# A change to a kernel

A Trainium2 kernel in raw Bass. Each change is traced through the code before it is run; then its result is given, and at the end why.

## The inputs

From the reference program:

~~~python
kernel_name = 'mk_flamingo_gated_d2_seqx_r4_57d6a2'
~~~

The reference program's inputs, by name, type and shape:

~~~text
x: float32 [8, 512, 512]
ctx_2048: float32 [8, 64, 512]
mask_BxS2_bk0: bool [8, 64]
g_xattn: float32 [2]
g_ffn: float32 [2]
L0_xattn_Wq: float32 [512, 512]
L0_xattn_Wg: float32 [512, 512]
L0_xattn_bg: float32 [512]
L0_xattn_Wkv: float32 [1024, 512]
L0_xattn_Wo: float32 [512, 512]
L0_ffn_proj1: float32 [2048, 512]
L0_ffn_proj1_bias: float32 [2048]
L0_ffn_proj2: float32 [512, 2048]
L0_ffn_proj2_bias: float32 [512]
L0_ffn_gate_w: float32 [512, 8]
L1_ffn_gate_weight: float32 [32, 512]
L1_ffn_gate_up_proj: float32 [32, 384, 512]
L1_ffn_down_proj: float32 [32, 512, 192]
L1_ffn_merge_groups: int32 [32]
L1_ffn_dominant_experts: int32 [8]
~~~

## The kernel

This version passes the check below. Parts that the changes do not touch are left out, as marked.

~~~python
import concourse.bass as bass
import concourse.mybir as mybir
F32 = mybir.dt.float32
F16 = mybir.dt.float16
I32 = mybir.dt.int32
U32 = mybir.dt.uint32
U8 = mybir.dt.uint8
ALU = mybir.AluOpType
ACT = mybir.ActivationFunctionType
AX = mybir.AxisListType
P = 128
NB, TOK, D = 8, 512, 512
NT = TOK // P
NC = D // P
CTX = 64
HEADS, HD = 16, 32
HPT = P // HD
HID = 2048
NH = HID // P
NE, NG, INTER, TOPK = 32, 8, 192, 8
GR = NG * INTER
NR = GR // P
Y_SCALE = 1024.0
W_TOP = 2.0 ** 14
A_TOP = 2.0 ** 15
P_SCALE = 2.0 ** 14
EXP_BITS = 0x7F800000
TINY = 2.0 ** -100
NORM2 = 516.0
class Signal:
    def __init__(self, sem):
        self.sem, self.n = sem, 0
class Queue:
    def __init__(self):
        self.steps = []
    def __call__(self, fn, sig=None, after=(), inc=1):
        self.steps.append((flat(after), fn, sig, inc))
        if sig is None:
            return None
        sig.n += inc
        return (sig, sig.n)
    def play(self, eng):
        seen = {}
        for waits, fn, sig, inc in self.steps:
            for s, v in waits:
                if seen.get(s, 0) < v:
                    eng.wait_ge(s.sem, v)
                    seen[s] = v
            ins = fn(eng)
            if sig is not None:
                ins.then_inc(sig.sem, inc)
def flat(events):
    if events is None:
        return []
    if isinstance(events, tuple) and len(events) == 2 and isinstance(events[0], Signal):
        return [events]
    return [e for x in events for e in flat(x)]
class Slot:
    def __init__(self, ap):
        self.ap, self.ready, self.free = ap, [], []
def build(nc, x_in, ctx_in, mask_in, gx_in, gf_in, wq, wg, bg, wkv, wo, w1, b1, w2, b2,
          gw, gup, dnp, mg, dom, xa, xb, out, stack):
    def sem(name):
        return Signal(stack.enter_context(nc.semaphore(name)))
    PE, ACTQ, DVE, POOL, SP = (Queue() for _ in range(5))
    KB = 256
    arena = stack.enter_context(nc.sbuf_tensor("arena", [P, 207 * KB], F32))
    def at(kb, words, dt=F32, parts=P):
        o = int(round(kb * KB))
        v = arena[0:parts, o:o + words]
        return v if dt == F32 else v.bitcast(dt)
    def pair(kb, k, n):
        w = k * n // 2
        r = "p (k n) -> p k n"
        return (at(kb, w, F16).rearrange(r, k=k),
                at(kb + w / KB, w, F16).rearrange(r, k=k))
# ... lines 77 to 87 left out
    macth_s = [Slot(pair(18 + 2 * i, 1, TOK)) for i in range(3)]
    wqT, wgT, woT = pair(64, NC, D), pair(72, NC, D), pair(80, NC, D)
    kvs = at(88, NB * NC * 132).rearrange("p (b j n) -> p b j n", b=NB, j=NC)
    gateT, upT = pair(64, NC, GR), pair(88, NC, GR)
# ... lines 92 to 97 left out
    yT_slots = [Slot(pair(152, NC, TOK)), Slot(pair(160, NC, TOK))]
    yn_s = [Slot(at(168 + 2 * i, D)) for i in range(2)]
    h_s = [Slot(at(172 + 2 * i, TOK)) for i in range(2)]
    hh_s = [Slot(pair(176 + 2 * i, 1, TOK)) for i in range(3)]
    stg = [Slot(at(182 + 2 * i, D)) for i in range(4)]
    top = [190.0]
    def small(words, dt=F32):
        o = top[0]
        top[0] += (words + 7) // 8 * 8 / KB
        assert top[0] <= 207
        return at(o, words, dt)
    ident = small(P)
    ident16 = small(P // 2, F16)
    att_s = [Slot(at(106 + 2 * i, D)) for i in range(3)] + [Slot(small(D))]
    bmask = at(63, 132)
    ones = at(62, INTER)
    masku = at(61, NB * CTX // 4, U8)
    gb2 = att_s[3].ap
    maskf = small(NB * CTX)
    chi = small(D // 2, F16)
    clo = small(D // 2, F16)
    junk = chi
    craw = at(182, D)
    cT = [at(184 + i / 2, NC * CTX // 2, F16).rearrange("p (c s) -> p c s", c=NC) for i in range(2)]
    sco = at(185, NT * CTX).rearrange("p (t s) -> p t s", t=NT)
    pcat = at(186, NT * P // 2, F16).rearrange("p (t s) -> p t s", t=NT)
    pT = at(187, TOK // 2, F16)
    wTs = [at(188 + i, TOK // 2, F16) for i in range(2)]
    prob = at(185, NT * NE).rearrange("p (t s) -> p t s", t=NT)
    prep = at(185.5, NT * NE).rearrange("p (t s) -> p t s", t=NT)
    wcat = small(NT * P // 2, F16).rearrange("p (t s) -> p t s", t=NT)
    onehot = small(GR // 2, F16)
    invg = small(NE)
    diag = small(NE)
    bgT, b1T = small(NC), small(NH)
    invq, invgt, inv1, invga, invup, invgw = (small(n) for n in (NC, NC, NH, NR, NR, 1))
    wmax = small(64)
    wpow = small(64)
    wrec = small(64)
    wsq = small(64)
    wbnd = small(64)
    gains = small(4)
    tanhg = small(4)
    stats = small(NT * 6).rearrange("p (t s) -> p t s", t=NT)
    mv = small(NT * 2).rearrange("p (t s) -> p t s", t=NT)
    vs, rs, nhalf = small(NT), small(NT), small(NT)
    onesP = small(P)
    halfm = small(2)
    msum = small(NB)
    mneg = small(CTX)
    r4 = [small(NT) for _ in range(6)]
    top8 = small(NT * 8).rearrange("p (t s) -> p t s", t=NT)
    sc = {k: small(1) for k in
          ("mo", "m2", "md", "mc", "mv", "b1", "bg", "bu", "so", "s2", "sd", "sc", "to", "t1", "td",
           "kd", "c_o", "c_2", "c_d", "u0", "u1", "u2")}
    mgi = small(1, I32)
    mgf = small(1)
    domt = small(NG, I32)
    bank = [Slot(stack.enter_context(nc.psum_tensor(f"bank{i}", [P, 512], F32))) for i in range(8)]
    ring = {"banks": list(range(8)), "at": 0}
    def next_bank():
        b = bank[ring["banks"][ring["at"] % len(ring["banks"])]]
        ring["at"] += 1
        return b
    def block4(b):
        return b.ap[:, :].rearrange("p (c n) -> p c n", c=NC)
    s_const, s_constp = sem("s_const"), sem("s_constp")
    s_in = sem("s_in")
    s_xl = [sem(f"s_xl{i}") for i in range(5)]
    s_xs = [sem(f"s_xs{i}") for i in range(5)]
    s_stg = [sem(f"s_stg{i}") for i in range(4)]
    s_ctx, s_kvn = sem("s_ctx"), sem("s_kvn")
    s_craw, s_b2 = sem("s_craw"), sem("s_b2")
    d = {k: sem("dve_" + k) for k in ("c", "ln", "w", "q", "kv", "att", "h", "res", "soft", "route", "cx", "s")}
    a = {k: sem("act_" + k) for k in ("c", "ln", "w", "q", "g", "kv", "att", "h", "soft", "route", "cx")}
    g = {k: sem("pool_" + k) for k in ("ln", "w", "q", "s", "x")}
    p = {k: sem("pe_" + k) for k in ("ln", "w", "proj", "kv", "nd", "at", "out", "h", "soft", "route", "cx")}
    def pe_tr(outap, inap, idn, sig=None, after=()):
        return PE(lambda e: e.transpose(outap, inap, idn), sig, after)
    def pe_mm(outap, l, r, start, stop, sig=None, after=()):
        return PE(lambda e: e.matmul(outap, l, r, start=start, stop=stop), sig, after)
    def v_ts(o, i, s1, s2, op0, op1, sig, after=(), q=None):
        if s2 is None:
            return (q or DVE)(lambda e: e.tensor_scalar(o, i, s1, None, op0), sig, after)
        return (q or DVE)(lambda e: e.tensor_scalar(o, i, s1, s2, op0, op1), sig, after)
    def v_tt(o, i, j, op, sig, after=(), q=None):
        return (q or DVE)(lambda e: e.tensor_tensor(o, i, j, op), sig, after)
    def v_stt(o, i, s, j, op0, op1, sig, after=()):
        return DVE(lambda e: e.scalar_tensor_tensor(out=o, in0=i, scalar=s, in1=j, op0=op0, op1=op1), sig, after)
    def v_red(o, i, op, sig, after=(), absolute=False):
        return DVE(lambda e: e.tensor_reduce(o, i, AX.X, op, apply_absolute_value=absolute), sig, after)
    def v_rec(o, i, sig, after=()):
        return DVE(lambda e: e.reciprocal(o, i), sig, after)
    def v_cp(o, i, sig, after=()):
        return DVE(lambda e: e.tensor_copy(o, i), sig, after)
    def act(o, i, f, sig, after=(), bias=None, scale=1.0, accum=None):
        kw = {}
        if bias is not None:
            kw["bias"] = bias
        if accum is not None:
            kw["accum_out"] = accum
        return ACTQ(lambda e: e.activation(o, i, f, scale=scale, **kw), sig, after)
    def load(o, i, sig, after=(), slow=False):
        return SP(lambda e: e.dma_start(o, i, allow_slow_non_contiguous=slow), sig, after, 16)
    def memset(ap, v):
        return POOL(lambda e: e.memset(ap, v), s_constp)
    memset(ident, 0.0)
    for c in (bmask, onehot, wcat[:, :, :]):
        memset(c, 0.0)
    memset(clo, 0.0)
    memset(ones, 1.0)
    memset(halfm, 0.0)
    e_ms = memset(nhalf, -0.5)
    e_id = POOL(lambda e: e.affine_select(out=ident, in_=ident, compare_op=ALU.not_equal, fill=1.0, base=0,
                                          pattern=[[-1, P]], channel_multiplier=1), s_constp, [e_ms])
    e_cst = e_id
    for hh in range(HPT):
        q0 = slice(hh * HD, (hh + 1) * HD)
        e_cst = POOL(lambda e, q0=q0: e.memset(bmask[q0, q0], 1.0), s_constp, [e_cst])
        e_cst = POOL(lambda e, q0=q0, hh=hh: e.memset(bmask[q0, P + hh:P + hh + 1], 1.0), s_constp, [e_cst])
    e_cst = POOL(lambda e: e.memset(halfm[0:CTX, 0:1], 1.0), s_constp, [e_cst])
    e_cst = POOL(lambda e: e.memset(halfm[CTX:P, 1:2], 1.0), s_constp, [e_cst])
    e_ones = POOL(lambda e: e.memset(onesP, 1.0), s_constp, [e_cst])
    e_i16 = v_cp(ident16, ident, d["c"], [e_id])
    def load_x(slot, src, b, after=()):
        i = x_slots.index(slot)
        v = src[b].rearrange("(t p) n -> p t n", p=P)
        slot.ready = load(slot.ap[:, :, :], v, s_xl[i], [slot.free, after])
        slot.free = []
    def store_x(slot, dst, b):
        i = x_slots.index(slot)
        v = dst[b].rearrange("(t p) n -> p t n", p=P)
        e = SP(lambda e: e.dma_start(v, slot.ap[:, :, :]), s_xs[i], [slot.ready], 16)
        slot.free = [e]
        return e
    x0_ready = [None] * NT
    def ln_stats(x):
        ev = []
        for t in range(NT):
            e = DVE(lambda e, t=t: e.bn_stats(stats[:, t, :], x.ap[:, t, :]), d["ln"],
                    [x0_ready[t] or x.ready])
            ev.append(DVE(lambda e, t=t: e.bn_aggr(mv[:, t, :], stats[:, t, :]), d["ln"], [e]))
        e = v_ts(vs, mv[:, :, 1], 1e-5, Y_SCALE ** -2, ALU.add, ALU.mult, d["ln"], ev)
        return [e, POOL(lambda e: e.tensor_tensor(rs, vs, nhalf, ALU.pow), g["ln"], [e])]
    def ln_norm(x, t, est):
        yn = yn_s[t % 2]
        yn.ready = v_ts(yn.ap, x.ap[:, t, :], mv[:, t, 0:1], rs[:, t:t + 1], ALU.subtract, ALU.mult,
                        d["ln"], [est, yn.free])
    def ln_turn(yT, t):
        yn = yn_s[t % 2]
        e = yn.ready
        b = next_bank()
        for c in range(NC):
            e2 = pe_tr(block4(b)[:, c, :], yn.ap[:, c * P:(c + 1) * P], ident,
                       p["ln"] if c == NC - 1 else None, [e, b.free, e_id])
        yn.free = [e2]
        cols = slice(t * P, (t + 1) * P)
        hi, lo = yT.ap[0][:, :, cols], yT.ap[1][:, :, cols]
        e3 = act(hi, block4(b), ACT.Copy, a["ln"], [e2, yT.free])
        e4 = v_tt(lo, block4(b), hi, ALU.subtract, d["ln"], [e3, yT.free])
        b.free = [e3, e4]
        if t == 0:
            yT.ready = []
        yT.ready.append(e4)
    def ln_tasks(x, yT):
        st = {}
        def stage0():
            st["e"] = ln_stats(x)
        def step(t):
            if t > 1:
                ln_turn(yT, t - 2)
            if t < NT:
                ln_norm(x, t, st["e"])
        return [stage0] + [lambda t=t: step(t) for t in range(NT + 2)]
    groups = []
    col = [0]
    late = []
    def flush():
        due = late[:]
        late.clear()
        for f in due:
            f()
    def split_group(b, hi, lo, e, scale, then):
        src = block4(b)[:, :, 0:hi.shape[2]]
        if scale is not None:
            e, scale = [e, ev_scale[scale]], sc["s" + scale]
        e3 = act(hi, src, ACT.Copy, a["w"], [e], scale=1.0 if scale is None else scale)
        def rest():
            if scale is None:
                e4 = v_tt(lo, src, hi, ALU.subtract, d["w"], [e3])
            else:
                e4 = v_stt(lo, src, scale, hi, ALU.mult, ALU.subtract, d["w"], [e3])
            b.free = [e3, e4]
            then(e4)
        late.append(rest)
    def turn_group(slot):
        b = next_bank()
        for c in range(NC):
            e = pe_tr(block4(b)[:, c, :], slot.ap[:, c * P:(c + 1) * P], ident,
                      p["w"] if c == NC - 1 else None, [slot.ready, b.free, e_id])
        slot.free = [e]
        return b, e
    def stage_load(i, segs, zero=False):
        slot = stg[i % 4]
        ev = slot.free
        if zero:
            ev = [POOL(lambda e: e.memset(slot.ap, 0.0), g["w"], [slot.free])]
        for dst, src in segs(slot.ap):
            slot.ready = load(dst, src, s_stg[i % 4], ev)
        slot.free = []
    def row_groups(nt, segs, dst, inv, squares=None, zero=False, done=None):
        done = squares or done
        c0 = col[0]
        col[0] += nt
        assert col[0] <= 64
        for t in range(nt):
            k = slice(c0 + t, c0 + t + 1)
            def pre(i, t=t, k=k):
                slot = stg[i % 4]
                e = v_red(wmax[:, k], slot.ap, ALU.max, d["w"], [slot.ready], absolute=True)
                e = v_ts(wpow[:, k].bitcast(U32), wmax[:, k].bitcast(U32), EXP_BITS, None,
                         ALU.bitwise_and, None, d["w"], [e])
                e = v_ts(wpow[:, k], wpow[:, k], TINY, None, ALU.max, None, d["w"], [e])
                e = v_rec(wrec[:, k], wpow[:, k], d["w"], [e])
                v_ts(inv[:, t:t + 1], wpow[:, k], 1.0 / (W_TOP * Y_SCALE), None, ALU.mult, None, d["w"])
                e = v_ts(slot.ap, slot.ap, wrec[:, k], W_TOP, ALU.mult, ALU.mult, g["w"], [e], q=POOL)
                slot.ready = [e]
            def post(i, t=t, k=k):
                slot = stg[i % 4]
                b, e = turn_group(slot)
                sq = []
                if squares is not None:
                    sq = [act(junk, slot.ap, ACT.Square, a["w"], [slot.ready, (a["w"], a["w"].n)], accum=wsq[:, k])]
                slot.free = [e] + sq
                split_group(b, *dst(t), e, None, lambda e: done(e, sq) if t == nt - 1 and done is not None else None)
            groups.append([lambda i, t=t: stage_load(i, lambda s: segs(t, s), zero), pre, post])
    def max_groups(n, segs, name, more=None):
        c0 = col[0]
        col[0] += n
        assert col[0] <= 64
        for t in range(n):
            def pre(i, t=t):
                slot = stg[i % 4]
                e = v_red(wmax[:, c0 + t:c0 + t + 1], slot.ap, ALU.max, d["w"], [slot.ready], absolute=True)
                slot.free = [e]
                if t == n - 1:
                    e = v_red(sc["m" + name], wmax[:, c0:c0 + n], ALU.max, d["w"], [e])
                    e = all_max(sc["m" + name], [e])
                    def rest():
                        ev_scale[name] = pow2_scale(sc["s" + name], sc["m" + name], [e])
                        if more is not None:
                            more(ev_scale[name])
                    late.append(rest)
            groups.append([lambda i, t=t: stage_load(i, lambda s: segs(t, s)), pre, lambda i: None])
    def all_max(ap, after):
        return POOL(lambda e: e.partition_all_reduce(ap, ap, P, bass.bass_isa.ReduceOp.max), g["s"], [after])
    def pow2_scale(o, m, after):
        e = v_ts(sc["u0"].bitcast(U32), m.bitcast(U32), EXP_BITS, None, ALU.bitwise_and, None, d["s"], after)
        e = v_ts(sc["u0"], sc["u0"], TINY, None, ALU.max, None, d["s"], [e])
        e = v_rec(sc["u1"], sc["u0"], d["s"], [e])
        return v_ts(o, sc["u1"], W_TOP, None, ALU.mult, None, d["s"], [e])
    def col_groups(n, segs, dst, scale, done=None):
        for t in range(n):
            def post(i, t=t):
                slot = stg[i % 4]
                b, e = turn_group(slot)
                split_group(b, *dst(t), e, scale, lambda e: done(e) if t == n - 1 and done is not None else None)
            groups.append([lambda i, t=t: stage_load(i, lambda s: segs(t, s)), lambda i: None, post])
    pipe = {"load": 0, "pre": 0, "post": 0}
    def weights(n=1):
        for _ in range(n):
            flush()
            if pipe["post"] >= len(groups):
                return
            if pipe["pre"] < len(groups):
                while pipe["load"] < min(len(groups), pipe["post"] + 4):
                    groups[pipe["load"]][0](pipe["load"])
                    pipe["load"] += 1
                groups[pipe["pre"]][1](pipe["pre"])
                pipe["pre"] += 1
            if pipe["pre"] - pipe["post"] >= 3 or pipe["pre"] == len(groups):
                groups[pipe["post"]][2](pipe["post"])
                pipe["post"] += 1
                if pipe["load"] < min(len(groups), pipe["post"] + 4):
                    groups[pipe["load"]][0](pipe["load"])
                    pipe["load"] += 1
    def weights_until(n):
        while pipe["post"] < n:
            weights(1)
        while late:
            flush()
    def rows_of(w):
        return lambda t, s: [(s, w[t * P:(t + 1) * P, :])]
    def to_cols(wT):
        return lambda t: (wT[0][:, :, t * P:(t + 1) * P], wT[1][:, :, t * P:(t + 1) * P])
    def squares_bound(names, c0, n, inv, bias=None):
        k = slice(c0, c0 + n)
        def done(e, sq):
            e = v_ts(wbnd[:, k], inv[:, 0:n], Y_SCALE, None, ALU.mult, None, d["s"], [e, sq, s_last("w")])
            e = v_tt(wbnd[:, k], wbnd[:, k], wbnd[:, k], ALU.mult, d["s"], [e])
            e = v_tt(wbnd[:, k], wbnd[:, k], wsq[:, k], ALU.mult, d["s"], [e])
            e = v_ts(wbnd[:, k], wbnd[:, k], NORM2, TINY, ALU.mult, ALU.max, d["s"], [e])
            if bias is not None:
                e2 = v_tt(wsq[:, k], bias, bias, ALU.mult, d["s"], [e, e_small])
                e = v_tt(wbnd[:, k], wbnd[:, k], wsq[:, k], ALU.add, d["s"], [e2])
                e = v_ts(wbnd[:, k], wbnd[:, k], 2.0, None, ALU.mult, None, d["s"], [e])
            e = v_red(sc[names], wbnd[:, k], ALU.max, d["s"], [e])
            ev_bound[names] = all_max(sc[names], [e])
        return done
    ev_bound, ev_scale = {}, {}
    def s_last(k):
        return (d[k], d[k].n)
    def pow_half(o, i, after):
        return POOL(lambda e: e.tensor_tensor(o, i, nhalf[:, 0:1], ALU.pow), g["s"], [after, e_ms])
    row_groups(NC, rows_of(wq), to_cols(wqT), invq)
    row_groups(NC, rows_of(wg), to_cols(wgT), invgt)
    for t in range(NT):
        x0_ready[t] = load(x_slots[0].ap[:, t, :], x_in[0, t * P:(t + 1) * P, :], s_xl[t])
    x_slots[0].ready = list(x0_ready)
    while pipe["load"] < 4:
        groups[pipe["load"]][0](pipe["load"])
        pipe["load"] += 1
    bcast = lambda v: v.partition_broadcast(P)
    kvn = at(44, 8 * D).rearrange("p (r n) -> p r n", r=8)
    for i, f in enumerate(ln_tasks(x_slots[0], yT_slots[0])):
        f()
        weights()
        if i == 3:
            load(gains[:, 0:2], bcast(gx_in), s_in)
            load(gains[:, 2:4], bcast(gf_in), s_in)
            load(masku.bitcast(I32), bcast(mask_in.rearrange("b s -> (b s)")), s_in)
            load(bgT, bg.rearrange("(j p) -> p j", p=P), s_in, slow=True)
            load(b1T, b1.rearrange("(j p) -> p j", p=P), s_in, slow=True)
            load(mgi[0:NE, :], mg.rearrange("(e o) -> e o", o=1), s_in)
            load(mgi[NE:2 * NE, :], mg.rearrange("(e o) -> e o", o=1), s_in)
            e_small = load(domt[0:1, :], dom.rearrange("(o g) -> o g", o=1), s_in)
        if i == 4:
            e_kvn = load(kvn, wkv.rearrange("(r p) n -> p r n", p=P), s_kvn)
            e_ctx = load(ctxn, ctx_in.rearrange("b s n -> (b s) n").rearrange("(t p) n -> p t n", p=P), s_ctx)
    x0_ready[:] = [None] * NT
    weights_until(NC)
    e_tg = act(tanhg, gains, ACT.Tanh, a["c"], [e_small])
    e_mf = v_cp(maskf, masku, d["c"], [e_small])
    e_bg = v_ts(bgT, bgT, 0.5, None, ALU.mult, None, d["c"], [e_small])
    e_va = v_red(msum, maskf.rearrange("p (b s) -> p b s", b=NB), ALU.max, d["c"], [e_mf])
    e_mgf = v_cp(mgf[0:2 * NE, :], mgi[0:2 * NE, :], d["c"], [e_small])
    for gg in range(NG):
        e_oh = v_ts(onehot[0:2 * NE, gg * INTER:(gg + 1) * INTER], ones[0:2 * NE, :], mgf[0:2 * NE, :], float(gg),
                    ALU.mult, ALU.is_equal, d["c"], [e_mgf, e_cst])
    def project(wT, tiles, yT, sig, step=None):
        b = next_bank()
        n = 0
        for h, l in ((0, 0), (0, 1), (1, 0)):
            for c in range(NC):
                e = pe_mm(b.ap[:, :], wT[l][:, c, tiles * P:(tiles + 1) * P], yT.ap[h][:, c, :],
                          n == 0, n == 3 * NC - 1, sig if n == 3 * NC - 1 else None,
                          [yT.ready, b.free, w_ready[id(wT)]] if n == 0 else ())
                n += 1
        b.ready = [e]
        return b, e
    w_ready = {}
    def weights_done(wT):
        w_ready[id(wT)] = [(d["w"], d["w"].n), (a["w"], a["w"].n)]
    kv_ready = {}
    def make_kv():
        e_ws, e_cs = [[], []], [[], []]
        for r in range(8):
            b = next_bank()
            for c in range(NC):
                e = pe_tr(block4(b)[:, c, :], kvn[:, r, c * P:(c + 1) * P], ident,
                          p["kv"] if c == NC - 1 else None, [e_kvn, b.free])
            o = wkvT[:, :, r * P:(r + 1) * P]
            e_w = act(o, block4(b), ACT.Copy, a["kv"], [e]) if r % 2 else v_cp(o, block4(b), d["kv"], [e])
            b.free = [e_w]
            e_ws[r % 2] = e_w
        for t in range(4):
            b = next_bank()
            for c in range(NC):
                e = pe_tr(block4(b)[:, c, :], ctxn[:, t, c * P:(c + 1) * P], ident,
                          p["kv"] if c == NC - 1 else None, [e_ctx, b.free])
            o = ctxT[:, :, t * P:(t + 1) * P]
            e_c = act(o, block4(b), ACT.Copy, a["kv"], [e]) if t % 2 else v_cp(o, block4(b), d["kv"], [e])
            b.free = [e_c]
            e_cs[t % 2] = e_c
            weights()
        e = v_red(sc["mc"], ctxn.rearrange("p t n -> p (t n)"), ALU.max, d["kv"], [e_ctx], absolute=True)
        e = all_max(sc["mc"], [e])
        kv_ready["sc"] = pow2_scale(sc["sc"], sc["mc"], [e])
        prev, st = [[]], {}
        def keys_values(t):
            rows = slice(t * P, (t + 1) * P)
            bk, bv = next_bank(), next_bank()
            for half, b in ((0, bk), (1, bv)):
                for c in range(NC):
                    e = pe_mm(b.ap[:, :], ctxT[:, c, rows], wkvT[:, c, half * D:(half + 1) * D], c == 0, c == NC - 1,
                              p["kv"] if c == NC - 1 else None, [e_ws, e_cs, b.free] if c == 0 else ())
                b.ready = [e]
            return bk, bv
        def keys(t, banks):
# ... lines 497 to 506 left out
            e2 = v_red(wmax[:, 60 + t:61 + t], block4(bv).rearrange("p c n -> p (c n)"), ALU.max, d["kv"],
                       [bv.ready], absolute=True)
            bv.free = [e2]
            return [e_k, e]
        def summary(t, e_kv):
            for half in range(2):
                for jj in range(0, NC, 2):
                    b = next_bank()
                    for j in (jj, jj + 1):
                        e = pe_mm(b.ap[:, (j - jj) * 132:(j - jj + 1) * 132], phik[:, j * P:(j + 1) * P],
                                  vaug[half][:, j, :], True, True, p["kv"] if j != jj else None,
                                  [e_kv, b.free])
                    prev[0] = e
# ... lines 520 to 523 left out
        for t in range(4):
            projected = keys_values(t)
            if t > 0:
                e2 = summary(t - 1, e_kv)
            flush()
            e_kv = keys(t, projected)
            weights()
        for j in range(EARLY):
            gate_tile(0, j)
# ... lines 533 to 538 left out
    EARLY = 2
    phi_free, tg_free = [], []
    phi_ready, tg_ready = {}, {}
    def q_tile(b, j):
        bk, e = project(wqT, j, yT_slots[0], p["proj"])
        hm, hr = h_s[0], h_s[1]
        e1 = v_ts(hm.ap, bk.ap[:, :], 0.0, None, ALU.min, None, d["q"], [e, hm.free])
        e2 = act(hr.ap, bk.ap[:, :], ACT.Relu, a["q"], [e1, hr.free], scale=invq[:, j:j + 1])
        e3 = act(phi[:, j, :], hm.ap, ACT.Exp, a["q"], [e1, phi_free], scale=invq[:, j:j + 1])
        bk.free = [e1, e2]
        hm.free = [e3]
        e4 = v_tt(phi[:, j, :], phi[:, j, :], hr.ap, ALU.add, g["q"], [e3, e2], q=POOL)
        hr.free = [e4]
        phi_ready[j] = e4
    def gate_tile(b, j):
        bk, e = project(wgT, j, yT_slots[0], p["proj"])
        yT_slots[0].free = [e]
        e1 = act(tg[:, j, :], bk.ap[:, :], ACT.Tanh, a["g"], [e, tg_free, e_bg, e_ih],
                 bias=bgT[:, j:j + 1], scale=invgt[:, j:j + 1])
        bk.free = [e1]
        tg_ready[j] = e1
    att = {}
    def numden(b, t):
        bb = [next_bank(), next_bank()]
        for j in range(NC):
            e = pe_mm(bb[j // 2].ap[:, (j % 2) * 132:(j % 2) * 132 + 132], phi[:, j, t * P:(t + 1) * P],
                      kvs[:, b, j, :], True, True, p["nd"] if j % 2 else None,
                      [phi_ready[j], bb[j // 2].free, kv_ready["kvs"]])
        phi_free[:] = [e]
        s = att_s[t]
        v = [x.ap[:, 0:264].rearrange("p (j n) -> p j n", j=2) for x in bb]
        for i in range(2):
            e1 = v_ts(zd_v(i), v[i][:, :, P:P + HPT], 1e-6, None, ALU.add, None, d["att"], [e, s_last("att")])
        e1 = v_rec(zr16, zd16, d["att"], [e1])
        for i in range(2):
            o = s.ap[:, i * 256:(i + 1) * 256].rearrange("p (j h e) -> p j h e", j=2, h=HPT)
            n = v[i][:, :, 0:P].rearrange("p j (h e) -> p j h e", h=HPT)
            z = zr16[:, 8 * i:8 * i + 8].rearrange("p (j h) -> p j h", j=2).unsqueeze(3).to_broadcast([P, 2, HPT, HD])
            e2 = v_tt(o, n, z, ALU.mult, d["att"], [e1, s.free])
            bb[i].free = [e2]
        s.ready = [e2]
        s.free = []
    zd16, zr16 = small(16), small(16)
    def zd_v(i):
        return zd16[:, 8 * i:8 * i + 8].rearrange("p (j h) -> p j h", j=2)
    aT = yT_slots[1]
    def gate_att(b, t):
        s = att_s[t]
        bk = next_bank()
        for j in range(NC):
            e = pe_tr(block4(bk)[:, j, :], s.ap[:, j * P:(j + 1) * P], ident,
                      p["at"] if j == NC - 1 else None, [s.ready, bk.free])
        s.free = [e]
        cols = slice(t * P, (t + 1) * P)
        w = yn_s[t % 2]
        wv = w.ap.rearrange("p (j n) -> p j n", j=NC)
        e1 = v_stt(wv, tg[:, :, cols], 1.0, block4(bk), ALU.add, ALU.mult, d["att"],
                   [e, w.free, [tg_ready[j] for j in range(NC)]])
        bk.free = [e1]
        tg_free[:] = [e1]
        e2 = act(aT.ap[0][:, :, cols], wv, ACT.Copy, a["att"], [e1, aT.free, kv_ready["to"]], scale=sc["to"])
        e3 = v_stt(aT.ap[1][:, :, cols], wv, sc["to"], aT.ap[0][:, :, cols], ALU.mult, ALU.subtract, d["att"],
                   [e2, aT.free])
        w.free = [e3]
        if t == 0:
            aT.ready = []
        aT.ready.append(e3)
    def project_out(b, t, x):
        bk = next_bank()
        n = 0
        cols = slice(t * P, (t + 1) * P)
        for h, l in ((0, 0), (0, 1), (1, 0)):
            for c in range(NC):
                e = pe_mm(bk.ap[:, :], aT.ap[h][:, c, cols], woT[l][:, c, :], n == 0, n == 3 * NC - 1,
                          p["out"] if n == 3 * NC - 1 else None,
                          [aT.ready[t], bk.free, w_ready[id(woT)]] if n == 0 else ())
                n += 1
        e1 = v_stt(x.ap[:, t, :], bk.ap[:, :], sc["c_o"], x.ap[:, t, :], ALU.mult, ALU.add, d["res"], [e, ev_co])
        bk.free = [e1]
        x.ready = [e1]
        return e
    xs = [x_slots[b % 3] for b in range(NB)]
    weights_done(wqT)
    load_x(xs[1], x_in, 1)
    for j in range(NC):
        q_tile(0, j)
        weights()
    weights_until(2 * NC)
    weights_done(wgT)
    e_ih = v_ts(invgt, invgt, 0.5, None, ALU.mult, None, d["s"], [s_last("w")])
    load_x(xs[2], x_in, 2)
    max_groups(NC, rows_of(wo), "o")
    col_groups(NC, rows_of(wo), lambda t: (woT[0][:, :, t * P:(t + 1) * P], woT[1][:, :, t * P:(t + 1) * P]), "o")
    make_kv()
    ev_co = []
    def scale_out(e):
        e = v_tt(sc["u2"], sc["to"], sc["so"], ALU.mult, d["s"], [e, kv_ready["to"]])
        e = v_rec(sc["u2"], sc["u2"], d["s"], [e])
        e = v_ts(sc["c_o"], sc["u2"], tanhg[:, 0:1], 0.5, ALU.mult, ALU.mult, d["s"], [e, e_tg])
        ev_co.append(e)
    weights_until(len(groups))
    weights_done(woT)
    scale_out(ev_scale["o"])
    row_groups(NH, rows_of(w1), to_cols(w1T), inv1,
               squares=squares_bound("b1", col[0], NH, inv1, b1T))
    col[0] = 0
    seg2 = lambda t, s: [(s, w2[(t // 4) * P:(t // 4 + 1) * P, (t % 4) * D:(t % 4 + 1) * D])]
    dst2 = lambda t: tuple(w2T[h][:, 4 * (t % 4):4 * (t % 4) + 4, (t // 4) * P:(t // 4 + 1) * P] for h in range(2))
    n_a = len(groups)
    def scale_2(e):
        e0 = pow_half(sc["u2"], sc["b1"], [ev_bound["b1"], e])
        def rest():
            e = v_ts(sc["t1"].bitcast(U32), sc["u2"].bitcast(U32), EXP_BITS, None, ALU.bitwise_and, None, d["s"], [e0])
            e = v_ts(sc["t1"], sc["t1"], A_TOP, None, ALU.mult, None, d["s"], [e])
            e = v_tt(sc["u2"], sc["t1"], sc["s2"], ALU.mult, d["s"], [e])
            e = v_rec(sc["u2"], sc["u2"], d["s"], [e])
            ev_2.append(v_ts(sc["c_2"], sc["u2"], tanhg[:, 2:3], None, ALU.mult, None, d["s"], [e, e_tg]))
        late.append(rest)
    ev_2 = []
    col[0] = 40
    max_groups(16, seg2, "2", scale_2)
    col_groups(16, seg2, dst2, "2")
    n_b = len(groups)
    e_sa = {}
    xf = [x_slots[i] for i in (2, 0, 1, 0, 1, 0, 1, 0)]
    owed = [0.0]
    rate = (n_b - pipe["post"] + 2) / (7 * 13.0 + 9)
    def some():
        flush()
        owed[0] += rate
        while owed[0] >= 1:
            weights()
            owed[0] -= 1
    norms = []
    for b in range(NB + 1):
        for j in range(NC):
            if 0 < b < NB:
                q_tile(b, j)
            if b > 0:
                gate_att(b - 1, j)
                if b == NB and j > 0:
                    project_out(b - 1, j - 1, xs[b - 1])
                some()
            if j == 1 and b < NB:
                norms = ln_tasks(xs[b + 1] if b + 1 < NB else xf[0], yT_slots[0])
                norms.pop(0)()
        if b < NB:
            for j in range(NC + 1):
                if j < NC and not (b == 0 and j < EARLY):
                    gate_tile(b, j)
                if j > 1:
                    numden(b, j - 2)
                if j == NC:
                    norms.pop(0)()
                    numden(b, NT - 1)
                some()
                if j in (1, 2):
                    norms.pop(0)()
        for t in range(NT - 1 if b == NB else 0, NT):
            if b > 0:
                e = project_out(b - 1, t, xs[b - 1])
            if norms:
                norms.pop(0)()
            some()
        if b > 0:
            aT.free = [e]
            e_sa[b - 1] = store_x(xs[b - 1], xa, b - 1)
            if b + 2 < NB:
                load_x(xs[b + 2], x_in, b + 2)
            elif b + 2 == NB:
                load_x(xf[0], xa, 0, [e_sa[0]])
            elif b + 1 == NB:
                load_x(xf[1], xa, 1, [e_sa[1]])
    e_gb = load(gb2, bcast(b2), s_b2, [att_s[3].free])
    e_gb = v_ts(gb2, gb2, tanhg[:, 2:3], None, ALU.mult, None, d["c"], [e_gb, e_tg])
    weights_until(n_b)
    weights_done(w1T)
    weights_done(w2T)
    regs = {}
    def dyn_load(dst, src_fn, gg, sig, after):
        def go(e):
            if gg not in regs:
                regs[gg] = e.value_load(domt[0:1, gg:gg + 1], min_val=0, max_val=NE - 1)
            return e.dma_start(dst, src_fn(regs[gg]))
        return SP(go, sig, after, 16)
    def expert_rows(off):
        def segs(t, s):
            found, r = [], t * P
            while r < (t + 1) * P:
                gg, i0 = divmod(r, INTER)
                n = min(INTER - i0, (t + 1) * P - r)
                found.append((s[r - t * P:r - t * P + n, :], gg,
                              lambda reg, i0=i0, n=n: gup[bass.ds(reg, 1), off + i0:off + i0 + n, :].rearrange("o r n -> (o r) n")))
                r += n
            return found
        return segs
    def expert_cols(t, s):
        found, r0 = [], (t % 3) * D
        r = r0
        while r < r0 + D:
            gg, i0 = divmod(r, INTER)
            n = min(INTER - i0, r0 + D - r)
            found.append((s[:, r - r0:r - r0 + n], gg,
                          lambda reg, i0=i0, n=n: dnp[bass.ds(reg, 1), (t // 3) * P:(t // 3 + 1) * P, i0:i0 + n]
                          .rearrange("o r n -> (o r) n")))
            r += n
        return found
    def stage_load_dyn(i, segs):
        slot = stg[i % 4]
        for dst, gg, src in segs(slot.ap):
            slot.ready = dyn_load(dst, src, gg, s_stg[i % 4], [slot.free, e_small])
        slot.free = []
    def dynamic(first, segs):
        for k, gr in enumerate(groups[first:]):
            gr[0] = lambda i, k=k: stage_load_dyn(i, lambda s: segs(k, s))
    col[0] = 0
    k0 = len(groups)
    row_groups(NR, expert_rows(0), to_cols(gateT), invga,
               squares=squares_bound("bg", col[0], NR, invga))
    dynamic(k0, expert_rows(0))
    k0 = len(groups)
    row_groups(NR, expert_rows(INTER), to_cols(upT), invup,
               squares=squares_bound("bu", col[0], NR, invup))
    dynamic(k0, expert_rows(INTER))
    ev_d = []
    def scale_d(e):
        pow_half(sc["u1"], sc["bg"], [ev_bound["bg"], e])
        e0 = pow_half(sc["u2"], sc["bu"], [ev_bound["bu"], e])
        def rest():
            e = v_tt(sc["td"], sc["u1"], sc["u2"], ALU.mult, d["s"], [e0])
            e = v_ts(sc["td"].bitcast(U32), sc["td"].bitcast(U32), EXP_BITS, None, ALU.bitwise_and, None, d["s"], [e])
            e = v_ts(sc["td"], sc["td"], A_TOP, None, ALU.mult, None, d["s"], [e])
            v_ts(sc["kd"], sc["td"], 1.0 / P_SCALE, None, ALU.mult, None, d["s"], [e])
            e = v_tt(sc["u2"], sc["td"], sc["sd"], ALU.mult, d["s"], [e])
            e = v_rec(sc["u2"], sc["u2"], d["s"], [e])
            ev_d.append(v_ts(sc["c_d"], sc["u2"], tanhg[:, 3:4], None, ALU.mult, None, d["s"], [e, e_tg]))
        late.append(rest)
    k0 = len(groups)
    max_groups(NR, expert_cols, "d", scale_d)
    dynamic(k0, expert_cols)
    k0 = len(groups)
    dstd = lambda t: tuple(dnT[h][:, 4 * (t % 3):4 * (t % 3) + 4, (t // 3) * P:(t // 3 + 1) * P] for h in range(2))
    col_groups(NR, expert_cols, dstd, "d")
    dynamic(k0, expert_cols)
    def gw_done(e, sq):
        e0 = v_ts(diag, ident[:, 0:NE], invgw, None, ALU.mult, None, d["s"], [s_last("w"), e])
        def rest():
            b = next_bank()
            e = pe_mm(b.ap[:, 0:NE], onesP, diag, True, True, p["route"], [e0, b.free, e_ones])
            e = v_cp(invg, b.ap[:, 0:NE], d["s"], [e])
            b.free = [e]
            ev_gw.append(e)
        late.append(rest)
    ev_gw = []
    row_groups(1, lambda t, s: [(s[0:NE, :], gw)], lambda t: (gwgroup[0], gwgroup[1]), invgw, zero=True, done=gw_done)
    gwgroup = [small(NC * NE // 2, F16).rearrange("p (c s) -> p c s", c=NC) for _ in range(2)]
    n_d = len(groups)
    ring["banks"], ring["at"] = [4, 5, 6, 7], 0
    acc = bank[0:4]
    PASSES = ((0, 0), (0, 1), (1, 0))
    def down(j, n, act_slot, wT, start_after):
        hv = act_slot.ap
        for t in range(NT):
            for i, (h, l) in enumerate(PASSES):
                e = pe_mm(acc[t].ap[:, :], hv[h][:, 0, t * P:(t + 1) * P], wT[l][:, j, :],
                          j == 0 and i == 0, j == n - 1 and i == 2,
                          p["out"] if (i == 2 and (t == NT - 1 or j == n - 1)) else None,
                          [act_slot.ready, start_after(t)] if i == 0 else ())
            if j == n - 1:
                acc[t].ready = [e]
        act_slot.free = [e]
    def up_gelu(b, j, yT):
        bk, e = project(w1T, j, yT, p["h"])
        hs, hh = h_s[j % 2], hh_s[(b * NH + j) % 3]
        e1 = act(hs.ap, bk.ap[:, :], ACT.Gelu, a["h"], [e, hs.free], bias=b1T[:, j:j + 1], scale=inv1[:, j:j + 1])
        bk.free = [e1]
        e2 = v_ts(hh.ap[0][:, 0, :], hs.ap, sc["t1"], None, ALU.mult, None, d["h"], [e1, hh.free, ev_2])
        e3 = v_stt(hh.ap[1][:, 0, :], hs.ap, sc["t1"], hh.ap[0][:, 0, :], ALU.mult, ALU.subtract, d["h"], [e2])
        hs.free = [e3]
        hh.ready = [e3]
    def add_bias(x):
        for t in range(NT):
            x.ready = [v_tt(x.ap[:, t, :], x.ap[:, t, :], gb2, ALU.add, g["x"], [x.ready, (d["ln"], d["ln"].n), e_gb], q=POOL)]
# ... lines 822 to 824 left out
    def residual(x, factor, ev):
        for t in range(NT):
            e = v_stt(x.ap[:, t, :], acc[t].ap[:, :], factor, x.ap[:, t, :], ALU.mult, ALU.add, d["res"],
                      [acc[t].ready, ev, x.ready])
            down_free[t] = [e]
        x.ready = [e]
    xs = [x_slots[(1, 3, 4)[b % 3]] for b in range(NB)]
    craw_ready = {}
    def load_context(b):
        load(craw[0:CTX, :], ctx_in[b], s_craw, [free["craw"]])
        craw_ready[b] = load(craw[CTX:P, :], ctx_in[b], s_craw, [free["craw"]])
    def attention_tasks(b):
        x, yT = xs[b], yT_slots[b % 2]
        L, M = ln_tasks(x, yT), ln_tasks(x, yT)
        st = {}
        def context():
            e = craw_ready[b]
            e1 = act(chi, craw, ACT.Copy, a["cx"], [e, kv_ready["sc"], free["chi"]], scale=sc["sc"])
            e2 = v_stt(clo[0:CTX, :], craw[0:CTX, :], sc["sc"][0:CTX, :], chi[0:CTX, :], ALU.mult, ALU.subtract,
                       d["cx"], [e1, free["chi"], e_ms])
            free["craw"] = [e1, e2]
            st["c"] = [e1, e2]
            if b + 1 < NB:
                load_context(b + 1)
        def turn_context():
            e1, e2 = st["c"]
            bk = next_bank()
            v16 = bk.ap[:, :].bitcast(F16).rearrange("p (h c n) -> p h c n", h=2, c=NC)
            for h, src in enumerate((chi, clo)):
                for c in range(NC):
                    e = pe_tr(v16[:, h, c, :], src[:, c * P:(c + 1) * P], ident16, p["cx"] if (h, c) == (1, NC - 1) else None,
                              [e1, e2, e_i16, bk.free])
            for h in range(2):
                e3 = v_cp(cT[h][:, :, :], v16[:, h, :, 0:CTX], d["cx"], [e, free["cT"]])
            bk.free = [e3]
            st["cT"] = e3
        def scores():
            bk = next_bank()
            v = bk.ap[:, 0:NT * CTX].rearrange("p (t s) -> p t s", t=NT)
            for t in range(NT):
                n = 0
                for h, l in PASSES:
                    for c in range(NC):
                        e = pe_mm(v[:, t, :], yT.ap[h][:, c, t * P:(t + 1) * P], cT[l][:, c, :], n == 0, n == 11,
                                  p["soft"] if n == 11 else None, [yT.ready, st["cT"], bk.free] if n == 0 else ())
                        n += 1
            free["cT"] = [e]
# ... lines 872 to 889 left out
        def turn_p():
            bk = next_bank()
            v16 = bk.ap[:, :].bitcast(F16)
            for t in range(NT):
                e = pe_tr(v16[:, t * P:(t + 1) * P], pcat[:, t, :], ident16, p["soft"] if t == NT - 1 else None,
                          [st["p"], bk.free])
            free["pcat"] = [e]
            st["pT"] = v_cp(pT, v16[:, 0:TOK], d["soft"], [e, free["pT"]])
            bk.free = [st["pT"]]
        def readout():
            e0 = v_rec(st_r, sc["sc"], d["soft"], [s_last("res")])
            e0 = v_ts(st_r, st_r, msum[:, b:b + 1], 1.0 / P_SCALE, ALU.mult, ALU.mult, d["soft"], [e0, e_va])
            e0 = v_ts(st_r, st_r, tanhg[:, 1:2], None, ALU.mult, None, d["soft"], [e0, e_tg])
            for t in range(NT):
                bk = next_bank()
                pe_mm(bk.ap[:, :], pT[:, t * P:(t + 1) * P], chi, True, False, None, [st["pT"], st["c"], bk.free])
                e = pe_mm(bk.ap[:, :], pT[:, t * P:(t + 1) * P], clo, False, True, p["soft"])
                e1 = v_stt(x.ap[:, t, :], bk.ap[:, :], st_r, x.ap[:, t, :], ALU.mult, ALU.add, d["res"], [e, e0, x.ready])
                bk.free = [e1]
            free["pT"] = free["chi"] = [e]
            x.ready = [e1]
        def router():
            bk = next_bank()
            v = bk.ap[:, 0:NT * NE].rearrange("p (t s) -> p t s", t=NT)
            for t in range(NT):
                n = 0
                for h, l in PASSES:
                    for c in range(NC):
                        e = pe_mm(v[:, t, :], yT.ap[h][:, c, t * P:(t + 1) * P], gwgroup[l][:, c, 0:NE], n == 0, n == 11,
                                  p["route"] if n == 11 else None, [yT.ready, bk.free, ev_gw] if n == 0 else ())
                        n += 1
            R = d["route"]
# ... lines 922 to 940 left out
        def turn_w():
            bk = next_bank()
            v16 = bk.ap[:, :].bitcast(F16)
            for t in range(NT):
                e = pe_tr(v16[:, t * P:(t + 1) * P], wcat[:, t, :], ident16, p["route"] if t == NT - 1 else None,
                          [st["w"], bk.free])
            free["wcat"] = [e]
            wT_ready[b] = v_cp(wTs[b % 2], v16[:, 0:TOK], d["route"], [e, wT_free[b % 2]])
            bk.free = [wT_ready[b]]
# ... lines 950 to 954 left out
    free, wT_ready, wT_free = {"wcat": []}, {}, [[], []]
    def second_phase():
        late = [[s.free for s in stg], (d["w"], d["w"].n), (a["w"], a["w"].n)]
        for k in ("craw", "cT", "chi", "pT", "pcat", "sco"):
            free[k] = late
        wT_free[:] = [late, late]
        load_context(0)
    total = NB * NH
    rate = (n_d - pipe["post"] + 2) / ((NB - 1) * 2.0 * NH - 8 * (NB - 1) - 8)
    owed = [0.0]
    side = []
    def beside():
        flush()
        if side:
            side.pop(0)()
        else:
            some()
    for J in range(total + 2):
        if J < total:
# ... lines 974 to 978 left out
        if J >= 2:
# ... lines 980 to 988 left out
            elif J < total:
# ... lines 990 to 993 left out
                elif jd == 1:
                    weights_until(n_d)
                    weights_done(gateT)
                    weights_done(upT)
                    weights_done(dnT)
                    second_phase()
                    side += attention_tasks(0)
# ... lines 1001 to 1006 left out
    def expert_tile(b, j, yT, beside):
# ... lines 1008 to 1011 left out
        bg_.free = [e1]
# ... lines 1013 to 1015 left out
        bu_.free = [e2]
        s.free = [e2]
        beside()
        bw = next_bank()
        e = pe_mm(bw.ap[:, :], onehot[:, j * P:(j + 1) * P], wTs[b % 2], True, True, p["h"],
                  [wT_ready[b], bw.free, e_oh])
        wT_free[b % 2] = [e]
        r, rh = mact_s[n % 3], macth_s[n % 3]
        e3 = v_stt(r.ap, bw.ap[:, :], sc["kd"], m.ap, ALU.mult, ALU.mult, d["h"], [e, e2, r.free, ev_d])
        bw.free = [e3]
        m.free = [e3]
        e4 = act(rh.ap[0][:, 0, :], r.ap, ACT.Copy, a["h"], [e3, rh.free])
        e5 = v_tt(rh.ap[1][:, 0, :], r.ap, rh.ap[0][:, 0, :], ALU.subtract, g["x"], [e4, rh.free], q=POOL)
        r.free = [e5]
# ... lines 1030 to 1054 left out
        def _(eng):
            SP.play(eng)
        @block.gpsimd
        def _(eng):
            POOL.play(eng)
        @block.scalar
        def _(eng):
            ACTQ.play(eng)
        @block.vector
        def _(eng):
            DVE.play(eng)
        @block.tensor
        def _(eng):
            PE.play(eng)
_NAMES = ["x", "ctx_2048", "mask_BxS2_bk0", "g_xattn", "g_ffn", "L0_xattn_Wq", "L0_xattn_Wg", "L0_xattn_bg",
# ... lines 1070 to 1072 left out
def kernel(**inputs):
# ... lines 1074 to 1079 left out
    for name in _NAMES:
# ... lines 1081 to 1084 left out
        args.append(nc.dram_tensor("in_" + name, v.shape, mybir.dt.from_np(v.dtype), kind="ExternalInput").ap())
    xa = nc.dram_tensor("x_after_attention", (NB, TOK, D), F32, kind="Internal").ap()
    xb = nc.dram_tensor("x_after_ffn", (NB, TOK, D), F32, kind="Internal").ap()
    out = nc.dram_tensor("out", (NB, TOK, D), F32, kind="ExternalOutput").ap()
# ... lines 1089 to 1093 left out
~~~

## The check

Each version is built for the chip and then run in the instruction-level simulator with its race detector on. The run must end, and the outputs must be finite and agree with the reference within bounds. A version can fail by a data race, a semaphore race, a deadlock, NaN or inf, wrong values, a read of memory that it has not written, or a refusal by the build. The simulator fills memory that was never written with NaN and refuses most reads of bytes that still belong to an earlier tile. The race detector takes semaphore waits and drains, with what follows from them, as order. Queue order serves between TensorE's matmuls and transposes, except in the row-tile case below; on another engine it does not order a compute instruction's write after an earlier compute instruction's read, whatever the distance. It also counts as data races, when nothing orders them, two engines on one PSUM bank and 32-partition quadrant, reads included; two matmuls from different row tiles of one tiling mode into one bank and quadrant; and two Pool instructions in which different Q7 cores both read or both write the same 16 partitions, the cores being counted from each operand's start partition. A wait on an engine's compute instruction covers its earlier compute instructions. Most reads of SBUF or PSUM bytes last written under another tensor's name are refused, padding included.

## Change 1, to the kernel above

~~~diff
--- before.py
+++ after.py
@@ -364,18 +364,19 @@
                 split_group(b, *dst(t), e, scale, lambda e: done(e) if t == n - 1 and done is not None else None)
             groups.append([lambda i, t=t: stage_load(i, lambda s: segs(t, s)), lambda i: None, post])
     pipe = {"load": 0, "pre": 0, "post": 0}
-    def weights(n=1):
-        for _ in range(n):
+    def weights(upto=None):
+        top = len(groups) if upto is None else upto
+        if True:
             flush()
-            if pipe["post"] >= len(groups):
+            if pipe["post"] >= top:
                 return
-            if pipe["pre"] < len(groups):
+            if pipe["pre"] < top:
                 while pipe["load"] < min(len(groups), pipe["post"] + 4):
                     groups[pipe["load"]][0](pipe["load"])
                     pipe["load"] += 1
                 groups[pipe["pre"]][1](pipe["pre"])
                 pipe["pre"] += 1
-            if pipe["pre"] - pipe["post"] >= 3 or pipe["pre"] == len(groups):
+            if pipe["pre"] - pipe["post"] >= 3 or pipe["pre"] >= top:
                 groups[pipe["post"]][2](pipe["post"])
                 pipe["post"] += 1
                 if pipe["load"] < min(len(groups), pipe["post"] + 4):
@@ -383,7 +384,7 @@
                     pipe["load"] += 1
     def weights_until(n):
         while pipe["post"] < n:
-            weights(1)
+            weights()
         while late:
             flush()
     def rows_of(w):
@@ -421,7 +422,7 @@
     kvn = at(44, 8 * D).rearrange("p (r n) -> p r n", r=8)
     for i, f in enumerate(ln_tasks(x_slots[0], yT_slots[0])):
         f()
-        weights()
+        weights(NC)
         if i == 3:
             load(gains[:, 0:2], bcast(gx_in), s_in)
             load(gains[:, 2:4], bcast(gf_in), s_in)
@@ -636,9 +637,7 @@
         e = v_rec(sc["u2"], sc["u2"], d["s"], [e])
         e = v_ts(sc["c_o"], sc["u2"], tanhg[:, 0:1], 0.5, ALU.mult, ALU.mult, d["s"], [e, e_tg])
         ev_co.append(e)
-    weights_until(len(groups))
-    weights_done(woT)
-    scale_out(ev_scale["o"])
+    n_o = len(groups)
     row_groups(NH, rows_of(w1), to_cols(w1T), inv1,
                squares=squares_bound("b1", col[0], NH, inv1, b1T))
     col[0] = 0
@@ -662,7 +661,7 @@
     e_sa = {}
     xf = [x_slots[i] for i in (2, 0, 1, 0, 1, 0, 1, 0)]
     owed = [0.0]
-    rate = (n_b - pipe["post"] + 2) / (7 * 13.0 + 9)
+    rate = (n_b - pipe["post"] + 2) / (7 * 13.0 + 4)
     def some():
         flush()
         owed[0] += rate
@@ -691,7 +690,8 @@
                 if j == NC:
                     norms.pop(0)()
                     numden(b, NT - 1)
-                some()
+                if b > 0 or j < NC:
+                    some()
                 if j in (1, 2):
                     norms.pop(0)()
         for t in range(NT - 1 if b == NB else 0, NT):
@@ -699,7 +699,12 @@
                 e = project_out(b - 1, t, xs[b - 1])
             if norms:
                 norms.pop(0)()
-            some()
+            if b > 0:
+                some()
+        if b == 0:
+            weights_until(n_o)
+            weights_done(woT)
+            scale_out(ev_scale["o"])
         if b > 0:
             aT.free = [e]
             e_sa[b - 1] = store_x(xs[b - 1], xa, b - 1)
~~~

### Trace

1. The hunks, in order.
- `weights(n=1)` becomes `weights(upto=None)`, one trip per call, bounded by `top`. It touches `pipe`, the `stg` slots and `late`.
- `weights_until` now calls `weights()`.
- The first norm loop calls `weights(NC)`, so it stops at group 4.
- `weights_until(len(groups))`, `weights_done(woT)` and `scale_out` leave their place. `n_o = len(groups)` records 16.
- The divisor in `rate` goes from 100 to 95.
- In b = 0, `some()` is skipped at j = 4.
- In b = 0, `some()` is skipped in the t loop. After that loop `weights_until(n_o)`, `weights_done(woT)` and `scale_out` run.

2. First norm loop, seven calls with top = 4. Calls 1 and 2 run pre 0 and pre 1. Call 3 runs pre 2 and post 0. Call 4 runs pre 3 and post 1. Calls 5 and 6 meet `pipe["pre"] >= top` and run posts 2 and 3. Call 7 flushes and returns. Is the last remainder in before `weights_done(wqT)`? Yes: `flush()` precedes the return, and `weights_until(NC)` drains `late`. Group i+4 is loaded only under `load < post + 4`, after post i has set `slot.free`.

3. `q_tile` loop: four calls run pre 4 to 7 and posts 4 and 5. `weights_until(2 * NC)` runs posts 6 and 7. `e_ih` waits `s_last("w")`, after every write of `invgt`. Sound.

4. `make_kv` starts with post = pre = 8 and len = 16. The printed part makes eight `weights()` calls. Posts start at the third (post 8), so after eight calls pre = 16 and post = 14. Call 4 runs pre 11 and queues the scale. Call 5 flushes it, before post 12 asks for `ev_scale["o"]`. Part of `make_kv` is left out; this count uses the printed calls.

5. Are `ev_co` and `w_ready[id(woT)]` present at their first use? `project_out` first runs in b = 1, after the block at the end of b = 0. `sc["u2"]` is next written by `scale_2`, after group 47 and behind later `d["s"]` events. Both close.

6. Rate: (64 - 14 + 2) / 95 = 0.547. In b = 0 the first j loop has no `some()`. The gate loop has four, at j = 0 to 3.
- j = 0: owed 0.547, no trip.
- j = 1: 1.09, one trip: pre 16, and since 17 - 14 = 3, post 14.
- j = 2: 0.64; its `flush()` runs the remainder of group 14.
- j = 3: 1.19, one trip: pre 17, post 15.

Groups 16 and 17 load slots 0 and 1, which groups 12 and 13 have freed.

7. What does post 15 leave open? `turn_group` takes a bank, say k. `split_group` issues the ACT copy into `hi`, but the DVE pass for `lo` and `b.free = [e3, e4]` sit in `rest`, put in `late`. Until a flush, bank k carries its older `free`, and its data must survive. How many `next_bank()` calls come before that flush?

8. The norm steps in b = 0: stage0 at j = 1 of the first loop; step 0 at j = 1 and step 1 at j = 2 of the gate loop, both before post 15. After post 15:
- j = 4: `numden(0, 2)` takes k+1 and k+2.
- j = 4: `norms.pop(0)()` is step 2, `ln_turn(0)`, taking k+3.
- j = 4: `numden(b, NT - 1)` takes k+4 and k+5. `if b > 0 or j < NC` is false, so nothing flushes.
- t = 0: step 3, `ln_turn(1)`, takes k+6.
- t = 1: step 4, `ln_turn(2)`, takes k+7.
- t = 2: step 5, `ln_turn(3)`, takes k+8, which is bank k again in a ring of eight.
- t = 3: no norm is left.

The flush comes only in `weights_until(n_o)`, where post is already 16 and `while late` runs the remainder. In the earlier form the `some()` at j = 4 flushed after five banks at most.

9. So `ln_turn(3)` transposes `yn` into bank k while group 15's `lo` pass has not been issued. Is this a race? The PE writes wait for `yn.ready` of `ln_norm(3)` on DVE. In step 3 that follows `ln_turn(1)`'s `v_tt`, which waited on an ACT copy issued after group 15's ACT copy. The weight's ACT read is therefore ordered before the overwrite.

10. The late DVE read: `v_stt(lo, src, scale, hi, ...)` sits on the DVE queue behind `ln_turn(3)`'s own `v_tt`. That one waited for the ACT copy of the same bank, which waited for the PE transposes. The read is thus ordered after the overwrite by waits. `b.free` then holds this later DVE event, which also covers the norm's readers. No unordered pair appears; the data is simply that of the norm. The bytes were written under the same bank tensor, so no read is refused.

11. Magnitude: `rs` is (var + eps) · 2^-20 to the power -1/2, so bank k holds normalised x times 1024, with entries of 1000 and more. `sc["so"]` is `W_TOP` over the power of two under max |wo|. For weights below 1 it is at least 2^15. Then `lo` = 1000 · 2^15 - hi is over 3·10^7, in an F16 tile whose largest finite value is 65504. The result is inf in `woT[1]` over columns 384 to 511. Only a max |wo| in the hundreds would keep these entries finite.

12. Where does it go? `project_out` multiplies `aT.ap[0]` by `woT[1]` in the pass (0, 1), for every batch. Infs of both signs meet in one sum and give NaN. `x.ap` takes it through `v_stt`, `store_x` writes it out, and the later norms spread it over whole rows.

13. Would unseen lines shift this? At post = 15 and pre = 16 on entry, the trip at j = 3 still runs post 15, at rate 0.537. Only an entry at post = 16 would avoid it, and the printed calls give 14. Later batches keep a `some()` per step. The new `weights` bounds and the moved `scale_out` hold.

14. Weighing: one fault, fixed by the order of emission and not by timing. Bank k is reused exactly at the eighth allocation, before the deferred `lo` pass. The accesses are ordered, so no race is expected. The overwritten source overflows F16, so inf and then NaN are forecast; finite wrong values are the runner-up.

Verdict before the run: it produces NaN or inf (chance of passing: 4 in 100).

### Result

The version produced NaN or inf.

~~~text
NonfiniteError: arena has 16374 nonfinite elements, 24.9847412109375%
~~~

## Trying a fix

Steps 8 to 11 found it: `ln_turn(3)` refills bank k before group 15's `lo` pass. The 16374 nonfinite `arena` elements, 24.98% of 65536, fit one 128-column quarter of a `woT[1][:, c, :]` operand. The remainder needs a flush within eight banks, without restoring `some()`.

~~~diff
--- before.py
+++ after.py
@@ -693,4 +693,6 @@
                 if b > 0 or j < NC:
                     some()
+                else:
+                    flush()
                 if j in (1, 2):
                     norms.pop(0)()
~~~

At b = 0, j = 4 the remainder of group 15 is issued after five further banks, before `ln_turn(1)`. `late` is then empty through the t loop. No trip or load is added, so the count stays at post 16. Group 13's remainder still waits across left-out lines until j = 0, but a second damaged quarter would have shown. A fault hidden in later rounds is the remaining risk. Chance of passing: 90 in 100.

The patched version passed the check.

The run confirms that one `flush()` at j = 4 of b = 0 cures the fault; the patched version was not run on a chip. The skipped `some()` calls, the moved block and the rate stay, so no part of the change is given up. "Group 13's remainder still waits across left-out lines until j = 0" guesses that those lines hold no flush. `next_bank()` still has no guard against a deferred reader.

## Why change 1 failed

The deciding rule comes from the code: `next_bank` checks nothing, and until `rest` is emitted a stale `b.free` admits the reuse of the bank. Before the change, `weights_until(len(groups))` finished `wo` and emptied `late` ahead of b = 0, and `some()` flushed in every step of its gate and t loops. A chip would be harmed too: the queues and waits fix the wrong order on every run (not run).

The trace in hindsight. Step 8 decided it, with step 7's question; steps 9 to 11 rightly turned it from a race into overflow. Recounted: post = 14 and pre = 16 after eight printed `weights()` calls; 52/95 = 0.547; post 15 at j = 3; the eighth further bank is k again; 51/95 = 0.537 still gives post 15 at j = 3. The count in step 4 rested on the printed part of `make_kv`; step 13 tested that. Step 4's "Call 5 flushes it" is not exact: the printed `flush()` before `keys(t, projected)` at t = 0 runs the scale, ahead of call 5; the order before post 12 is as step 4 has it. The result settles the magnitude doubt of step 11: max |wo| is not in the hundreds. The spread in step 12 into x and later norms is not shown, since the message gives a single count in `arena`, which fits the weights. The patched version's pass, with `flush()` at j = 4 as the sole addition, bears out the bank count.

To carry over. Where a bank's last reader and its `free` event are queued by a deferred callback, count the `next_bank()` calls up to the next `flush()` whenever a change removes, skips or moves a call that also flushes, or takes more banks before it; at the length of the ring, eight here and four once `ring["banks"]` is cut, the bank comes round again.
